# A change to a kernel

A Trainium2 kernel in raw Bass. Each change is traced through the code before it is run; then its result is given, and at the end why.

## The inputs

The reference program's inputs, by name, type and shape:

~~~text
x: float32 [8, 128, 128, 128]
L0_conv_Wq: float32 [128, 128]
L0_conv_bq: float32 [128]
L0_conv_Wk: float32 [128, 128]
L0_conv_bk: float32 [128]
L0_conv_Wv: float32 [128, 128]
L0_conv_bv: float32 [128]
L0_conv_W1: float32 [256, 128]
L0_conv_b1: float32 [256]
L0_conv_W2: float32 [128, 256]
L0_conv_b2: float32 [128]
L1_conv_w_conv1_pw: float32 [128, 128, 1, 1]
L1_conv_b_conv1_pw: float32 [128]
L1_conv_w_conv1_dw: float32 [128, 1, 3, 3]
L1_conv_b_conv1_dw: float32 [128]
L1_conv_w_conv2_g: float32 [16, 8, 3, 3]
L1_conv_b_conv2_g: float32 [16]
L1_conv_w_conv2_pw: float32 [16, 8, 1, 1]
L1_conv_b_conv2_pw: float32 [16]
L1_conv_w_conv211: float32 [16, 128, 1, 1]
L1_conv_b_conv211: float32 [16]
L1_conv_attgamma: float32 [1, 16, 1, 1]
L1_conv_ga1: float32 [1, 128, 1, 1]
L1_conv_selfb: float32 [1, 16, 128]
L1_conv_selfw: float32 [1, 16, 2304]
~~~

## The kernel

This version passes the check below. Parts that the changes do not touch are left out, as marked.

~~~python
from contextlib import ExitStack
import concourse.bass as bass
from concourse import mybir
FP32 = mybir.dt.float32
FP32R = mybir.dt.float32r
ALU = mybir.AluOpType
ACT = mybir.ActivationFunctionType
AXIS_X = mybir.AxisListType.X
C = 128
H = W = 128
GS = 8
WIN = GS * GS
HID = 256
BANK = 512
TILES_PER_IMAGE = H // GS
PAIRS = W // GS // 2
HALF = W // 2
ROWS = 16
BANDS_PER_IMAGE = H // ROWS
PAD = 2
WP = W + 2
XROWS = ROWS + 4
EROWS = ROWS + 2
CHUNK_ROWS = BANK // W
CHUNKS = ROWS // CHUNK_ROWS
PW_CHUNKS = XROWS // CHUNK_ROWS
TAPS = 9
NSET = 16
Q = CHUNKS * TAPS
PRODUCTS = 12
TAP_BUFFERS = 4
HALVES = ((0, 10), (10, 18))
VECTOR_MERGES = tuple(TAPS * j + t for j in range(CHUNKS) for t in (0, 2)) + (4, 22)
POOL_MERGES = tuple(TAPS * j + 6 for j in range(CHUNKS))
OPS = [op for q in range(Q) for op in [("product", q)] + [("merge", q - 2)] * (q - 2 in VECTOR_MERGES)]
OP_COUNT = {op: i + 1 for i, op in enumerate(OPS)}
PARTNERS = {q + 1 for q in VECTOR_MERGES + POOL_MERGES}
TERMS = [q for q in range(Q) if q not in PARTNERS]
VECTOR_TERMS = [q for q in TERMS if q not in POOL_MERGES]
TERM_SLOT = {q: q + (7 if q in POOL_MERGES else 3 if q in VECTOR_MERGES else 1) for q in TERMS}
FIRST_TERM = [min((TERM_SLOT[q], q) for q in TERMS if q // TAPS == j)[1] for j in range(CHUNKS)]
LAST_TERM = [max((TERM_SLOT[q], q) for q in TERMS if q // TAPS == j)[1] for j in range(CHUNKS)]
TERM_COUNT = {q: i + 1 for i, q in enumerate(sorted(VECTOR_TERMS, key=lambda q: (TERM_SLOT[q], q)))}
BACK_SLOTS = [TERM_SLOT[LAST_TERM[j]] + 2 for j in range(CHUNKS)]
ATT_HIGH, ATT_LOW = 23.2, 25
CONV_SLOTS = 18
COEFFICIENT_SLOT = 21
PW_SLOTS = [25, 27, 29, 31, 33]
def at_least(engine, semaphore, value):
    if isinstance(value, int) and value <= 0:
        return
    engine.wait_ge(semaphore, value)
def pipelined(engine, steps, parts, step):
    def peeled(s):
        step([s - k if 0 <= s - k < steps else None for k in range(parts)], s % 2)
    for s in range(4):
        peeled(s)
    with engine.Fori(2, steps // 2) as i:
        for s in range(2):
            step([i * 2 + (s - k) for k in range(parts)], s)
    for s in range(steps, steps + parts - 1):
        peeled(s)
def window_pair(image_rows, pair):
    return image_rows[:, :, 2 * GS * pair:2 * GS * (pair + 1)].rearrange("c h (w v) -> c w h v", w=2)
def score_window(slot, half):
    group, odd = divmod(slot, 2)
    return 4 * group + ((3, 1) if odd else (0, 2))[half]
def windows(in_window_order):
    return in_window_order.rearrange("c w (h v) -> c w h v", v=GS)
def mix_tokens(nc, x, x2, Wq, bq, Wk, bk, Wv, bv, W1, b1, W2, b2):
# ... lines 71 to 73 left out
    with ExitStack() as ctx:
        def sb(name, shape, dt=FP32):
            return ctx.enter_context(nc.sbuf_tensor(name, shape, dt))
        def bank(name, banks=1):
            return ctx.enter_context(nc.psum_tensor(name, [C, banks * BANK], FP32))
        def sem(name):
            return ctx.enter_context(nc.semaphore(name))
        raw = sb("raw", [C, 7, C])
        wT = sb("wT", [C, 7, C])
        ident = sb("ident", [C, C])
        bias_q, bias_k, bias_v, bias_2 = (sb(f"bias_{n}", [C, 1]) for n in "qkv2")
        bias_1 = sb("bias_1", [C, 2])
# ... lines 86 to 100 left out
        xo = [sb(f"xo{p}", [C, GS, W]) for p in range(2)]
        ring = [bank(f"ring{p}") for p in range(2)]
        ps_s = bank("ps_s")
        ps_ta = bank("ps_ta", 2)
        ps_w2 = bank("ps_w2", 2)
        loaded = sem("loaded")
        ident_zero, ident_ready = sem("ident_zero"), sem("ident_ready")
# ... lines 108 to 110 left out
        x_in = [sem(f"x_in{p}") for p in range(2)]
# ... lines 112 to 117 left out
        def input_count(m, p):
            return (m - p) // 2 * 16 + 16 if isinstance(m, int) else (m - p) * 8 + 16
        def half(t, h):
            return t[:, :, HALF * h:HALF * (h + 1)]
        def x_tile(n):
            first = (n % TILES_PER_IMAGE) * GS
            return x[bass.ds(n // TILES_PER_IMAGE, 1), :, bass.ds(first, GS), :].rearrange("b c h w -> (b c) h w")
        def x2_tile(n):
            first = (n % TILES_PER_IMAGE) * GS + PAD
            return x2[bass.ds(n // TILES_PER_IMAGE, 1), :, bass.ds(first, GS), :].rearrange("b c h w -> (b c) h w")
        with nc.Block() as block:
            @block.sync
            def _(sp):
# ... lines 131 to 134 left out
                for m in range(2):
                    sp.dma_start(bias_1[:, m:m + 1], b1[m * C:(m + 1) * C].rearrange("(c a) -> c a", a=1)).then_inc(loaded, 16)
                sp.dma_start(xt[0][:, :, :], x_tile(0)).then_inc(x_in[0], 16)
                sp.dma_start(xt[1][:, :, :], x_tile(1)).then_inc(x_in[1], 16)
                sp.wait_ge(zeros_ready, 1)
                for r in (0, H + PAD):
                    sp.dma_start(x2[:, :, r:r + PAD, :].rearrange("b c h w -> c b (h w)"), zero_rows[:, :, :]).then_inc(zeros_stored, 16)
                def load_and_store(n, p, uses, more=True):
                    if more:
                        sp.wait_ge(x1_ready, 2 * n + 2)
                        sp.dma_start(xt[p][:, :, :], x_tile(n + 2)).then_inc(x_in[p], 16)
                    sp.wait_ge(xo_ready, 2 * n + 2)
                    sp.dma_start(x2_tile(n), xo[p][:, :, :]).then_inc(stored[p], 16)
# ... lines 148 to 156 left out
            def _(pool):
                nc.gpsimd.memset(ident[:, :], 0.0).then_inc(ident_zero, 1)
                pool.wait_ge(ident_zero, 1)
                nc.gpsimd.affine_select(out=ident[:, :], in_=ident[:, :], compare_op=ALU.not_equal, fill=1.0, base=0,
                                        pattern=[[-1, C]], channel_multiplier=1).then_inc(ident_ready, 1)
                nc.gpsimd.memset(zero_rows[:, :, :], 0.0).then_inc(zeros_ready, 1)
                nc.gpsimd.memset(probsT[:, :, :], 0.0).then_inc(zeros_ready, 1)
            @block.tensor
            def _(pe):
                pe.wait_ge(loaded, 16 * 13)
                pe.wait_ge(ident_ready, 1)
                for i in range(7):
                    if i >= 2:
                        pe.wait_ge(wt_ready, i - 1)
                    nc.tensor.matmul(ring[i % 2][:, 0:C], raw[:, i, :], ident[:, :], is_transpose=True,
                                     start=True, stop=True).then_inc(wt_done, 1)
                pe.wait_ge(wt_ready, 7)
                def project(m, p, which):
                    if which == 0:
                        at_least(pe, x_in[p], input_count(m, p))
                    for h in range(2):
                        if which == 0 and isinstance(m, int) and m == 1:
                            pe.wait_ge(qkv_ready, 5 + h)
                        elif which == 0:
                            at_least(pe, gelu_ready, 4 * m - 5 + h)
                        else:
                            pe.wait_ge(qkv_ready, 6 * m + 1 + h)
                        nc.tensor.matmul(ring[h][:, :], wT[:, which, :], half(xt[p], h), start=True, stop=True).then_inc(qkv_done, 1)
                def values(m, p):
                    pe.wait_ge(xw_ready, m + 1)
                    for h in range(2):
                        pe.wait_ge(qkv_ready, 6 * m + 3 + h)
                        for j in range(PAIRS // 2):
                            mm = nc.tensor.matmul(ring[h][:, C * j:C * (j + 1)], xw[:, PAIRS * h + 2 * j:PAIRS * h + 2 * j + 2, :], wT[:, 2, :],
                                                  start=(j == 0), stop=(j == PAIRS // 2 - 1), skip_group_check=True)
                        mm.then_inc(qkv_done, 1)
                def window_scores(m):
                    pe.wait_ge(qkv_ready, 6 * m + 4)
                    at_least(pe, centred, m)
                    for a in range(2):
                        for j in range(PAIRS):
                            w = score_window(j, a)
                            mm = nc.tensor.matmul(ps_s[WIN * a:WIN * (a + 1), WIN * j:WIN * (j + 1)],
                                                  q_sb[:, w, :], k_sb[:, w, :],
                                                  start=(j == 0), stop=(j == PAIRS - 1), skip_group_check=True)
                    mm.then_inc(s_done, 1)
                def transpose_probs(n):
                    pe.wait_ge(probs_ready, n + 1)
                    at_least(pe, x1_ready, 2 * n - 1)
                    for g in range(PAIRS // 2):
                        mm = nc.tensor.matmul(ps_ta[:, C * g:C * (g + 1)], probs[:, 2 * g:2 * g + 2, :], ident[:, :],
                                              is_transpose=True, start=True, stop=True)
                    mm.then_inc(t_done, 1)
                def attend(n, p):
                    pe.wait_ge(probsT_ready, n + 1)
                    pe.wait_ge(qkv_ready, 6 * n + 6)
                    for h in range(2):
                        out = ps_ta[:, BANK * h:BANK * (h + 1)].rearrange("c (h w) -> c h w", h=GS)
                        for j in range(PAIRS // 2):
                            pair = h * PAIRS // 2 + j
                            mm = nc.tensor.matmul(window_pair(out, j), vT[p][:, pair, :], probsT[:, pair, :],
                                                  start=(j == 0), stop=(j == PAIRS // 2 - 1), skip_group_check=True)
                        mm.then_inc(av_done, 1)
                def mlp_up(n, front):
                    pe.wait_ge(x1_ready, 2 * n + 2)
                    for h in range(2):
                        for m in range(2):
# ... lines 224 to 229 left out
                            nc.tensor.matmul(ring[m][:, :], wT[:, 3 + m, :], x1[:, 4 * h:4 * h + 4, :],
                                             start=True, stop=True).then_inc(w1_done, 1)
                def mlp_down(n):
                    for h in range(2):
                        pe.wait_ge(gelu_ready, 4 * n + 2 + 2 * h)
                        at_least(pe, xo_ready, 2 * n - 1 + h)
                        for m in range(2):
                            mm = nc.tensor.matmul(ps_w2[:, BANK * h:BANK * (h + 1)], wT[:, 5 + m, :], hidden[:, h, m, :],
                                                  start=(m == 0), stop=(m == 1))
                        mm.then_inc(w2_done, 1)
                def step(items, p):
                    m, n = items
                    if m is not None:
                        project(m, p, 0)
                        project(m, p, 1)
                    if n is not None:
                        transpose_probs(n)
                    if m is not None:
                        values(m, p)
                    if n is not None:
                        attend(n, 1 - p)
                    if m is not None:
                        window_scores(m)
                    if n is not None:
                        mlp_up(n, m is not None)
                        mlp_down(n)
                pipelined(pe, tiles, 2, step)
            @block.scalar
            def _(act):
                act.wait_ge(loaded, 16 * 13)
                act.wait_ge(zeros_ready, 2)
                def step(items, p):
                    m, n = items
                    if m is not None:
                        at_least(act, s_done, m)
                        for i, (dst, bias) in enumerate(((q_sb, bias_q), (k_sb, bias_k))):
                            for h in range(2):
                                act.wait_ge(qkv_done, 6 * m + 2 * i + h + 1)
                                nc.scalar.activation(windows(dst[:, PAIRS * h:PAIRS * (h + 1), :]),
                                                     ring[h][:, :].rearrange("c (h w v) -> c w h v", h=GS, v=GS),
                                                     ACT.Identity, bias=bias[:, 0:1]).then_inc(qkv_ready, 1)
                    if n is not None:
                        act.wait_ge(t_done, n + 1)
                        at_least(act, av_done, 2 * n)
                        low = ps_ta[WIN:C, 0:BANK].rearrange("l (g b k) -> l g b k", b=2, k=WIN)
                        nc.scalar.activation(probsT[0:WIN, :, 0:WIN], ps_ta[0:WIN, 0:BANK].rearrange("l (j k) -> l j k", k=WIN), ACT.Copy)
                        for b in range(2):
                            a = nc.scalar.activation(probsT[WIN:C, b:PAIRS:2, WIN:C], low[:, :, 1 - b, :], ACT.Copy)
                        a.then_inc(probsT_ready, 1)
                    if m is not None:
                        for h in range(2):
                            act.wait_ge(qkv_done, 6 * m + 5 + h)
                            nc.scalar.activation(vT[p][:, 4 * h:4 * h + 4, :], ring[h][:, :].rearrange("c (h w) -> c h w", h=4),
                                                 ACT.Copy).then_inc(qkv_ready, 1)
                    if n is not None:
                        at_least(act, w2_done, 2 * n)
                        for h in range(2):
                            for i in range(2):
                                act.wait_ge(w1_done, 4 * n + 2 * h + i + 1)
                                nc.scalar.activation(hidden[:, h, i, :], ring[i][:, :], ACT.Gelu,
                                                     bias=bias_1[:, i:i + 1]).then_inc(gelu_ready, 1)
                    if m is not None:
                        act.wait_ge(centred, m + 1)
                        at_least(act, probs_ready, m)
                        nc.scalar.activation(expd[:, :, :], scores[:, :, :], ACT.Exp, scale=scale).then_inc(exp_done, 1)
                pipelined(act, tiles, 2, step)
            @block.vector
            def _(dve):
# ... lines 298 to 300 left out
                def stores_done(n, p):
                    if isinstance(n, int):
                        at_least(dve, stored[p], (n - p) // 2 * 16)
                    else:
                        dve.wait_ge(stored[p], (n - p) * 8)
                def step(items, p):
                    m, n = items
                    if m is not None:
                        dve.wait_ge(x_in[p], input_count(m, p))
                        at_least(dve, qkv_done, 6 * m)
                        nc.vector.tensor_copy(windows(xw[:, :, :]), xt[p][:, :, :].rearrange("c h (w v) -> c w h v", v=GS)).then_inc(xw_ready, 1)
                    if n is not None:
                        at_least(dve, w1_done, 4 * n)
                        at_least(dve, xo_ready, 2 * n)
                        for h in range(2):
                            dve.wait_ge(av_done, 2 * n + h + 1)
                            nc.vector.scalar_tensor_tensor(
                                out=half(x1, h), in0=ps_ta[:, BANK * h:BANK * (h + 1)].rearrange("c (h w) -> c h w", h=GS),
                                scalar=bias_v[:, 0:1], in1=half(xt[1 - p], h), op0=ALU.add, op1=ALU.add).then_inc(x1_ready, 1)
                    if m is not None:
                        s = ps_s[:, :].rearrange("k (j l) -> k j l", l=WIN)
                        dve.wait_ge(s_done, m + 1)
                        nc.vector.reduce_max(row_max[:, :], s, AXIS_X).then_inc(maxed, 1)
                        dve.wait_ge(maxed, m + 1)
                        at_least(dve, exp_done, m)
                        nc.vector.tensor_tensor(scores[:, :, :], s, row_max[:, :].unsqueeze(2).to_broadcast([C, PAIRS, WIN]),
                                                ALU.subtract).then_inc(centred, 1)
                    if n is not None:
                        stores_done(n, 1 - p)
                        for h in range(2):
                            dve.wait_ge(w2_done, 2 * n + h + 1)
                            nc.vector.scalar_tensor_tensor(
                                out=xo[1 - p][:, 4 * h:4 * h + 4, :], in0=ps_w2[:, BANK * h:BANK * (h + 1)].rearrange("c (h w) -> c h w", w=W),
                                scalar=bias_2[:, 0:1], in1=x1[:, 4 * h:4 * h + 4, :], op0=ALU.add, op1=ALU.add).then_inc(xo_ready, 1)
                    if m is not None:
                        dve.wait_ge(exp_done, m + 1)
                        nc.vector.reduce_sum(row_sum[:, :], expd[:, :, :], AXIS_X).then_inc(summed, 1)
                        dve.wait_ge(summed, m + 1)
                        nc.vector.reciprocal(row_inv[:, :], row_sum[:, :]).then_inc(inverted, 1)
                        dve.wait_ge(inverted, m + 1)
                        at_least(dve, t_done, m)
                        nc.vector.tensor_tensor(probs[:, :, :], expd[:, :, :], row_inv[:, :].unsqueeze(2).to_broadcast([C, PAIRS, WIN]),
                                                ALU.mult).then_inc(probs_ready, 1)
                pipelined(dve, tiles, 2, step)
def convolve(nc, x2, out, w_pw, b_pw, w_dw, b_dw, w_g, b_g, w_att, b_att, w_211, b_211, gamma, ga1, selfb, selfw):
    images = out.shape[0]
    bands = images * BANDS_PER_IMAGE
    SLOTS = 2 * TAPS + 1
    with ExitStack() as ctx:
        ctx.enter_context(nc.allow_non_contiguous_dma(reason="small transposed weights"))
        def sb(name, shape, dt=FP32):
            return ctx.enter_context(nc.sbuf_tensor(name, shape, dt))
        def bank(name, banks=1):
            return ctx.enter_context(nc.psum_tensor(name, [C, banks * BANK], FP32))
        def sem(name):
            return ctx.enter_context(nc.semaphore(name))
        ident = sb("ident2", [C, C])
        pw_raw = sb("pw_raw", [C, C])
        pwT = sb("pwT", [C, C])
        bias_pw, bias_dw = sb("bias_pw", [C, 1]), sb("bias_dw", [C, 1])
        dw = sb("dw", [C, TAPS])
# ... lines 362 to 371 left out
        ga_row = sb("ga_row", [C, C])
        basis = sb("basis", [C, SLOTS, C], FP32R)
        flag_top, flag_bottom = sb("flag_top", [C, bands]), sb("flag_bottom", [C, bands])
        bias_top, bias_bottom = sb("bias_top", [C, bands]), sb("bias_bottom", [C, bands])
        xin = [sb(f"xin{p}", [C, XROWS, WP]) for p in range(2)]
        e0 = [sb(f"e0_{p}", [C, XROWS, WP]) for p in range(2)]
        enh = [sb(f"enh{p}", [C, 2, EROWS, WP]) for p in range(2)]
        enh_x = sb("enh_x", [C, ROWS, W])
        tap_sb = [sb(f"tap{i}", [C, HALVES[0][1], W]) for i in range(TAP_BUFFERS)]
        h_sb = sb("h_sb", [C, BANK])
        h_up = sb("h_up", [C, BANK])
        h_prod = sb("h_prod", [C, BANK])
        att_hi = sb("att_hi", [C, BANK], FP32R)
        att_lo = sb("att_lo", [C, BANK], FP32R)
        att = [sb(f"att{p}", [C, CHUNKS, BANK], FP32R) for p in range(2)]
        products = sb("products", [C, PRODUCTS, 2, BANK])
        summedT = [sb(f"summedT{i}", [C, BANK]) for i in range(2)]
        out_sb = sb("out_sb", [C, ROWS, W])
        ps_k = [bank(f"ps_k{i}", 2) for i in range(2)]
        ps_t = [bank(f"ps_t{i}") for i in range(2)]
        ps_f = bank("ps_f")
        ps_m = bank("ps_m")
        loaded, zeroed, ident_ready = sem("loaded2"), sem("zeroed"), sem("ident_ready2")
        mask_step, setup_step, pwT_done, basis_ready = sem("mask_step"), sem("setup_step"), sem("pwT_done"), sem("basis_ready")
        flags_ready = sem("flags_ready")
        x_in = [sem(f"band_in{p}") for p in range(2)]
        pw_done, e0_ready = sem("pw_done"), sem("e0_ready")
        conv_done, h_ready, moved, h_prod_ready = sem("conv_done"), sem("h_ready"), sem("moved"), sem("h_prod_ready")
        att_done, att_hi_ready, att_lo_ready = sem("att_done"), sem("att_hi_ready"), sem("att_lo_ready")
        att_in = [sem(f"att_in{p}") for p in range(2)]
        tap_ready, dw_done, enh_ready, enh_x_ready = sem("tap_ready"), sem("dw_done"), sem("enh_ready"), sem("enh_x_ready")
        swapped = [[sem(f"swapped{p}_{h}") for h in range(2)] for p in range(2)]
        k_done, product_ready, term_done = sem("k_done"), sem("product_ready"), sem("term_done")
        pool_merged, pool_term_done = sem("pool_merged"), sem("pool_term_done")
        sum_done, sumT_ready, back_done, out_ready = sem("sum_done"), sem("sumT_ready"), sem("back_done"), sem("out_ready")
        stored = [sem(f"chunk_stored{j}") for j in range(CHUNKS)]
        LOADS = 7 + CHUNKS * 5 + CHUNKS + 4 * 2
        ring_memory = products[:, :, :, :].rearrange("c a s n -> c (a s n)")
        sw_raw = ring_memory[:, 0:2 * TAPS * C]
        basis_full = ring_memory[:, 2 * TAPS * C:2 * TAPS * C + SLOTS * C].rearrange("c (s n) -> c s n", n=C)
        def rounds(n, p, each):
            return (n - p) // 2 * each if isinstance(n, int) else (n - p) * (each // 2)
        def x_band(n):
            return x2[bass.ds(n // BANDS_PER_IMAGE, 1), :, bass.ds((n % BANDS_PER_IMAGE) * ROWS, XROWS), :].rearrange("b c h w -> (b c) h w")
        def out_chunk(n, j):
            first = (n % BANDS_PER_IMAGE) * ROWS + CHUNK_ROWS * j
            return out[bass.ds(n // BANDS_PER_IMAGE, 1), :, bass.ds(first, CHUNK_ROWS), :].rearrange("b c h w -> (b c) h w")
        with nc.Block() as block:
            @block.sync
            def _(sp):
                sp.wait_ge(zeroed, 1)
                count = [0]
                def load(dst, src):
                    sp.dma_start(dst, src).then_inc(loaded, 16)
                    count[0] += 1
                def column(v):
                    return v.rearrange("(c a) -> c a", a=1)
# ... lines 429 to 448 left out
                def swap_channels(m, p, h):
                    sp.wait_ge(enh_ready, 2 * m + h + 1)
                    lo, hi = HALVES[h]
                    for i in range(2):
                        sp.dma_start(enh[p][i:C:2, 1, lo:hi, :], enh[p][1 - i:C:2, 0, lo:hi, :]).then_inc(swapped[p][h], 16)
                def loads(m, p):
                    at_least(sp, enh_x_ready, m - 1)
                    sp.dma_start(xin[p][:, :, 1:W + 1], x_band(m)).then_inc(x_in[p], 16)
                def attention_rows(m, p):
                    sp.wait_ge(att_hi_ready, m + 1)
                    for block_row, src in ((0, att_hi), (1, att_hi), (2, att_lo), (3, att_lo)):
                        if block_row == 2:
                            sp.wait_ge(att_lo_ready, m + 1)
                        for j in range(CHUNKS):
                            sp.dma_start(att[p][32 * block_row:32 * block_row + NSET, j, :].bitcast(FP32),
                                         src[32 * j:32 * j + NSET, :].bitcast(FP32)).then_inc(att_in[p], 16)
                def store(n, j):
                    sp.wait_ge(out_ready, CHUNKS * n + j + 1)
                    sp.dma_start(out_chunk(n, j), out_sb[:, CHUNK_ROWS * j:CHUNK_ROWS * (j + 1), :]).then_inc(stored[j], 16)
                def step(items, p):
                    l, m, n, o = items
                    b = 1 - p
                    if n is not None:
                        swap_channels(n, p, 1)
                    if o is not None:
                        store(o, CHUNKS - 1)
                    if l is not None:
                        loads(l, p)
                    if n is not None:
                        store(n, 0)
                    if m is not None:
                        swap_channels(m, b, 0)
                        attention_rows(m, b)
                    if n is not None:
                        store(n, 1)
                        store(n, 2)
# ... lines 485 to 488 left out
            def _(pool):
# ... lines 490 to 500 left out
                nc.gpsimd.memset(g_mask[:, :], 1.0)
                nc.gpsimd.memset(ident[:, :], 0.0).then_inc(zeroed, 1)
                pool.wait_ge(zeroed, 1)
                nc.gpsimd.affine_select(out=ident[:, :], in_=ident[:, :], compare_op=ALU.not_equal, fill=1.0, base=0,
                                        pattern=[[-1, C]], channel_multiplier=1).then_inc(ident_ready, 1)
                nc.gpsimd.affine_select(out=g_mask[:, :], in_=g_mask[:, :], compare_op=ALU.is_ge, fill=0.0, base=0,
# ... lines 507 to 515 left out
                def add_tap(m, p, h, t):
                    lo, hi = HALVES[h]
                    add = (TAPS - 1) * h + t - 1
                    pool.wait_ge(tap_ready, 2 * TAPS * m + TAPS * h + t + 1)
                    at_least(pool, dw_done, 2 * (TAPS - 1) * m + add)
                    own = enh[p][:, 0, lo:hi, 1:W + 1]
                    nc.gpsimd.tensor_tensor(own, own, tap_sb[add % TAP_BUFFERS][:, 0:hi - lo, :], ALU.add).then_inc(dw_done, 1)
                def add_input(n, p):
                    pool.wait_ge(dw_done, 2 * (TAPS - 1) * (n + 1))
                    at_least(pool, sum_done, CHUNKS * n)
                    nc.gpsimd.tensor_tensor(enh_x[:, :, :], enh[p][:, 0, 1:ROWS + 1, 1:W + 1],
                                            xin[p][:, 2:ROWS + 2, 1:W + 1], ALU.add).then_inc(enh_x_ready, 1)
                def merge(n, index):
                    q = POOL_MERGES[index]
                    pool.wait_ge(product_ready, len(OPS) * n + OP_COUNT["product", q + 1])
                    lead = products[:, q % PRODUCTS, :, :]
                    nc.gpsimd.tensor_tensor(lead, lead, products[:, (q + 1) % PRODUCTS, :, :], ALU.add).then_inc(pool_merged, 1)
                def step(items, p):
                    l, m, n, o = items
                    b = 1 - p
                    def taps(h, first, last):
                        if m is not None:
                            for t in range(first, last):
                                add_tap(m, b, h, t)
                    if o is not None:
                        merge(o, 3)
                    taps(0, 1, 3)
                    if n is not None:
                        add_input(n, p)
                        merge(n, 0)
                    taps(0, 3, 7)
                    if n is not None:
                        merge(n, 1)
                    taps(0, 7, TAPS)
                    taps(1, 1, 4)
                    if n is not None:
                        merge(n, 2)
                    taps(1, 4, TAPS)
                pipelined(pool, bands, 4, step)
            @block.tensor
            def _(pe):
                pe.wait_ge(loaded, 16 * (LOADS))
                pe.wait_ge(ident_ready, 1)
                nc.tensor.matmul(ps_m[:, 0:C], pw_raw[:, :], ident[:, :], is_transpose=True, start=True, stop=True).then_inc(pwT_done, 1)
                pe.wait_ge(basis_ready, 1)
                def pointwise(m, p, c):
                    if c == 0:
                        pe.wait_ge(x_in[p], rounds(m, p, 16) + 16)
                        at_least(pe, att_lo_ready, m)
                    else:
                        pe.wait_ge(e0_ready, PW_CHUNKS * m + c)
                    nc.tensor.matmul(ps_m[:, :], pwT[:, :], xin[p][:, CHUNK_ROWS * c:CHUNK_ROWS * (c + 1), 1:W + 1],
                                     start=True, stop=True).then_inc(pw_done, 1)
                def group_taps(m, p, first, last):
                    for i in range(first, last):
                        t, j = divmod(i, CHUNKS)
                        if i == 0:
                            pe.wait_ge(e0_ready, PW_CHUNKS * m + PW_CHUNKS)
                        dy, dx = divmod(t, 3)
                        r = 1 + CHUNK_ROWS * j + dy
                        mm = nc.tensor.matmul(ps_m[32 * j:32 * j + 32, :], gT[:, t, :], xin[p][:, r:r + CHUNK_ROWS, dx:dx + W],
                                              start=(t == 0), stop=(t == TAPS - 1))
                        if i == TAPS * CHUNKS - 1:
                            mm.then_inc(conv_done, 1)
                def coefficients(m):
                    pe.wait_ge(h_prod_ready, m + 1)
                    nc.tensor.matmul(ps_m[:, :], attA[:, :, :], h_prod[:, :], start=True, stop=False)
                    nc.tensor.matmul(ps_m[:, :], attB[:, :, :], h_sb[:, :], start=False, stop=True).then_inc(att_done, 1)
                def basis_kernels(n, p, q):
                    j, t = divmod(q, TAPS)
                    if q >= 2:
                        pe.wait_ge(product_ready, len(OPS) * n + OP_COUNT["product", q - 2])
                    else:
                        at_least(pe, product_ready, len(OPS) * (n - 1) + OP_COUNT["product", q + Q - 2])
                    for s in range(2):
                        mm = nc.tensor.matmul(ps_k[q % 2][:, BANK * s:BANK * (s + 1)], basis[:, 2 * t + s, :], att[p][:, j, :],
                                              start=True, stop=True)
                    mm.then_inc(k_done, 1)
                def add_term(n, q):
                    j = q // TAPS
                    if q in POOL_MERGES:
                        pe.wait_ge(pool_merged, len(POOL_MERGES) * n + POOL_MERGES.index(q) + 1)
                    else:
                        kind = "merge" if q in VECTOR_MERGES else "product"
                        pe.wait_ge(product_ready, len(OPS) * n + OP_COUNT[kind, q])
                    if q == FIRST_TERM[j]:
                        at_least(pe, sumT_ready, CHUNKS * n + j - 1)
                    for s in range(2):
                        for r in range(CHUNK_ROWS):
                            mm = nc.tensor.matmul(ps_t[j % 2][:, C * r:C * (r + 1)], products[:, q % PRODUCTS, s, C * r:C * (r + 1)],
                                                  ident[:, :], is_transpose=True, start=(q == FIRST_TERM[j] and s == 0 and r == 0),
                                                  stop=False, skip_group_check=True)
                    mm.then_inc(pool_term_done if q in POOL_MERGES else term_done, 1)
                    if q == LAST_TERM[j]:
                        if j == 0:
                            pe.wait_ge(enh_x_ready, n + 1)
                        for r in range(CHUNK_ROWS):
                            mm = nc.tensor.matmul(ps_t[j % 2][:, C * r:C * (r + 1)], enh_x[:, CHUNK_ROWS * j + r, :], ident[:, :],
                                                  is_transpose=True, start=False, stop=(r == CHUNK_ROWS - 1), skip_group_check=True)
                        mm.then_inc(sum_done, 1)
                def back(n, p, j):
                    at_least(pe, out_ready, CHUNKS * n + j)
                    nc.tensor.matmul(ps_f[:, :], basis[:, SLOTS - 1, :], att[p][:, j, :], start=True, stop=False, skip_group_check=True)
                    pe.wait_ge(sumT_ready, CHUNKS * n + j + 1)
                    for r in range(CHUNK_ROWS):
                        mm = nc.tensor.matmul(ps_f[:, C * r:C * (r + 1)], summedT[j % 2][:, C * r:C * (r + 1)], ident[:, :],
                                              is_transpose=True, start=False, stop=(r == CHUNK_ROWS - 1), skip_group_check=True)
                    mm.then_inc(back_done, 1)
                def step(items, p):
                    l, m, n, o = items
                    b = 1 - p
                    for q in range(Q):
                        if n is not None and q + 2 < Q:
                            basis_kernels(n, p, q + 2)
                        elif m is not None and q + 2 >= Q:
                            if q + 2 == Q:
                                pe.wait_ge(att_in[b], rounds(m, b, 256) + 256)
                            basis_kernels(m, b, q + 2 - Q)
                        for band, parity, slot in ((o, b, q + Q), (n, p, q)):
                            if band is not None:
                                for at in sorted(TERMS, key=lambda at: (TERM_SLOT[at], at)):
                                    if TERM_SLOT[at] == slot:
                                        add_term(band, at)
                                if slot in BACK_SLOTS:
                                    back(band, parity, BACK_SLOTS.index(slot))
                        if m is not None:
                            if q < CONV_SLOTS:
                                group_taps(m, b, 2 * q, 2 * q + 2)
                            if q == COEFFICIENT_SLOT:
                                coefficients(m)
                        if l is not None and q in PW_SLOTS:
                            pointwise(l, p, PW_SLOTS.index(q))
                pipelined(pe, bands, 4, step)
            @block.scalar
            def _(act):
                act.wait_ge(flags_ready, 1)
                def e0_rows(m, p, c):
                    act.wait_ge(pw_done, PW_CHUNKS * m + c + 1)
                    if c == 0:
                        at_least(act, tap_ready, 2 * TAPS * (m - 1))
                    ps = ps_m[:, :].rearrange("c (h w) -> c h w", w=W)
                    pieces = [(0, 4, bias_pw[:, 0:1])]
                    if c == 0:
                        pieces = [(0, 2, bias_top[:, bass.ds(m, 1)]), (2, 4, bias_pw[:, 0:1])]
                    if c == PW_CHUNKS - 1:
                        pieces = [(0, 2, bias_pw[:, 0:1]), (2, 4, bias_bottom[:, bass.ds(m, 1)])]
                    for lo, hi, bias in pieces:
                        a = nc.scalar.activation(e0[p][:, CHUNK_ROWS * c + lo:CHUNK_ROWS * c + hi, 1:W + 1], ps[:, lo:hi, :],
                                                 ACT.Identity, bias=bias)
                    a.then_inc(e0_ready, 1)
                def h_rows(m):
                    act.wait_ge(conv_done, m + 1)
                    nc.scalar.activation(h_sb[:, :], ps_m[:, :], ACT.Identity, bias=bias_h[:, 0:1]).then_inc(h_ready, 1)
                def att_high(m, p):
                    act.wait_ge(att_done, m + 1)
                    if isinstance(m, int) and m == 0:
                        pass
                    else:
                        act.wait_ge(att_in[1 - p], rounds(m - 1, 1 - p, 256) + 256)
                    nc.scalar.activation(att_hi[:, :], ps_m[:, :], ACT.Identity, bias=bias_att[:, 0:1]).then_inc(att_hi_ready, 1)
                def clear_outside(m, p, h):
                    act.wait_ge(dw_done, (TAPS - 1) * (2 * m + h + 1))
                    row, flag = ((0, flag_top), (EROWS - 1, flag_bottom))[h]
                    nc.scalar.activation(enh[p][:, 0, row, 1:W + 1], enh[p][:, 0, row, 1:W + 1], ACT.Copy,
                                         scale=flag[:, bass.ds(m, 1)]).then_inc(enh_ready, 1)
                def sum_out(n, j):
                    act.wait_ge(sum_done, CHUNKS * n + j + 1)
                    at_least(act, back_done, CHUNKS * n + j - 1)
                    nc.scalar.activation(summedT[j % 2][:, :], ps_t[j % 2][:, :], ACT.Copy).then_inc(sumT_ready, 1)
                def chunk_out(n, j):
                    act.wait_ge(back_done, CHUNKS * n + j + 1)
                    at_least(act, stored[j], 16 * n)
                    nc.scalar.activation(out_sb[:, CHUNK_ROWS * j:CHUNK_ROWS * (j + 1), :],
                                         ps_f[:, :].rearrange("c (h w) -> c h w", w=W), ACT.Copy).then_inc(out_ready, 1)
                def tap_product(m, p, h, t):
                    dy, dx = divmod(t, 3)
                    lo, hi = HALVES[h]
                    src = e0[p][:, lo + dy:hi + dy, dx:dx + W]
                    if t == 0:
                        if h == 0:
                            act.wait_ge(e0_ready, PW_CHUNKS * m + PW_CHUNKS)
                            at_least(act, enh_x_ready, m - 1)
                            for swap in swapped[p]:
                                at_least(act, swap, rounds(m, p, 32))
                            at_least(act, product_ready, len(OPS) * (m - 1))
                        nc.scalar.activation(enh[p][:, 0, lo:hi, 1:W + 1], src, ACT.Identity, bias=bias_dw[:, 0:1],
                                             scale=dw[:, 0:1]).then_inc(tap_ready, 1)
                    else:
                        add = (TAPS - 1) * h + t - 1
                        at_least(act, dw_done, 2 * (TAPS - 1) * m + add + 1 - TAP_BUFFERS)
                        nc.scalar.activation(tap_sb[add % TAP_BUFFERS][:, 0:hi - lo, :], src, ACT.Copy, scale=dw[:, t:t + 1]).then_inc(tap_ready, 1)
                TIMES = ([(at, tap_product, 1, (0, t)) for t, at in enumerate((0, 0.1, 2, 3, 10, 12, 13.5, 15, 17))] +
                         [(at, tap_product, 1, (1, t)) for t, at in enumerate((19.5, 20, 21.5, 23, 25, 27.5, 29, 30.5, 32))] +
                         [(TERM_SLOT[LAST_TERM[j]] + 1, sum_out, 2, (j,)) for j in range(CHUNKS)] +
                         [(BACK_SLOTS[j] + 1, chunk_out, 2, (j,)) for j in range(CHUNKS)] +
                         [(at + 1, e0_rows, 0, (c,)) for c, at in enumerate(PW_SLOTS)] +
                         [(CONV_SLOTS + 0.5, h_rows, 1, ()), (ATT_HIGH, att_high, 1, ()),
                          (22, clear_outside, 1, (0,)), (Q + 1, clear_outside, 1, (1,))])
                def step(items, p):
                    for at, action, part, args in sorted(TIMES, key=lambda entry: entry[0] % Q):
                        k = part + (at >= Q)
                        if items[k] is not None:
                            if action in (sum_out, chunk_out, h_rows):
                                action(items[k], *args)
                            else:
                                action(items[k], (p + k) % 2, *args)
                pipelined(act, bands, 4, step)
            @block.vector
            def _(dve):
# ... lines 725 to 734 left out
                for t in range(TAPS):
                    for i in range(2):
                        for s in range(2):
                            col = 2 * TAPS * i + TAPS * (i ^ s) + t
                            nc.vector.tensor_tensor(basis_full[:, 2 * t + s, :].rearrange("n (g i) -> n g i", i=2)[:, :, i:i + 1],
                                                    by_group[:, :, col:col + 1], ga[:, :, i:i + 1], ALU.mult)
                nc.vector.tensor_tensor(basis_full[:, SLOTS - 1, :], sb_raw[:, :], ga_row[:, :], ALU.mult).then_inc(setup_step, 1)
                dve.wait_ge(setup_step, 1)
                nc.vector.tensor_copy(basis[:, :, :], basis_full[:, :, :]).then_inc(setup_step, 1)
                dve.wait_ge(setup_step, 2)
                for r in (32, 96):
                    nc.vector.tensor_tensor(basis[r:r + 32, :, :], basis_full[r:r + 32, :, :], basis[r:r + 32, :, :].bitcast(FP32),
                                            ALU.subtract)
                dve.wait_ge(pwT_done, 1)
                nc.vector.tensor_copy(pwT[:, :], ps_m[:, 0:C]).then_inc(basis_ready, 1)
                def buffer_free(n, q):
                    before, at = (n, q - PRODUCTS) if q >= PRODUCTS else (n - 1, q - PRODUCTS + Q)
                    if at in POOL_MERGES:
                        at_least(dve, pool_term_done, len(POOL_MERGES) * before + POOL_MERGES.index(at) + 1)
                    elif at in VECTOR_TERMS:
                        at_least(dve, term_done, len(VECTOR_TERMS) * before + TERM_COUNT[at])
                    elif at - 1 in POOL_MERGES:
                        at_least(dve, pool_merged, len(POOL_MERGES) * before + POOL_MERGES.index(at - 1) + 1)
                    else:
                        at_least(dve, product_ready, len(OPS) * before + OP_COUNT["merge", at - 1])
                def product(n, p, q):
                    j, t = divmod(q, TAPS)
                    dy, dx = divmod(t, 3)
                    r = CHUNK_ROWS * j + dy
                    dve.wait_ge(k_done, Q * n + q + 1)
                    buffer_free(n, q)
                    nc.vector.tensor_tensor(products[:, q % PRODUCTS, :, :].rearrange("c s (h w) -> c s h w", w=W),
                                            ps_k[q % 2][:, :].rearrange("c (s h w) -> c s h w", s=2, w=W),
                                            enh[p][:, :, r:r + CHUNK_ROWS, dx:dx + W], ALU.mult).then_inc(product_ready, 1)
                def merge(n, q):
                    dve.wait_ge(product_ready, len(OPS) * n + OP_COUNT["product", q + 1])
                    lead = products[:, q % PRODUCTS, :, :]
                    nc.vector.tensor_tensor(lead, lead, products[:, (q + 1) % PRODUCTS, :, :], ALU.add).then_inc(product_ready, 1)
                def step(items, p):
                    l, m, n, o = items
                    for q in range(Q):
                        if m is not None and q == 19:
                            dve.wait_ge(h_ready, m + 1)
                        if n is not None:
                            if q in (0, 2 * TAPS):
                                dve.wait_ge(swapped[p][q > 0], rounds(n, p, 32) + 32)
                            product(n, p, q)
                            if ("merge", q - 2) in OPS:
                                merge(n, q - 2)
                        if m is not None:
                            if q == 19:
                                nc.vector.stream_shuffle(h_up[:, :], h_sb[:, :],
                                                         [(i + NSET // 2) % 32 for i in range(32)]).then_inc(moved, 1)
                            if q == 20:
                                dve.wait_ge(moved, m + 1)
                                nc.vector.tensor_tensor(h_prod[:, :], h_sb[:, :], h_up[:, :], ALU.mult).then_inc(h_prod_ready, 1)
                            if q == ATT_LOW:
                                dve.wait_ge(att_hi_ready, m + 1)
                                nc.vector.scalar_tensor_tensor(out=att_lo[:, :], in0=ps_m[:, :], scalar=bias_att[:, 0:1],
                                                               in1=att_hi[:, :].bitcast(FP32), op0=ALU.add,
                                                               op1=ALU.subtract).then_inc(att_lo_ready, 1)
                pipelined(dve, bands, 4, step)
def build(nc, x, Wq, bq, Wk, bk, Wv, bv, W1, b1, W2, b2, w_pw, b_pw, w_dw, b_dw, w_g, b_g, w_att, b_att,
          w_211, b_211, gamma, ga1, selfb, selfw, out):
    scratch = nc.dram_tensor("layer0_out", (x.shape[0], C, H + 2 * PAD, W), FP32, kind="Internal").ap()
    mix_tokens(nc, x, scratch, Wq, bq, Wk, bk, Wv, bv, W1, b1, W2, b2)
    convolve(nc, scratch, out, w_pw, b_pw, w_dw, b_dw, w_g, b_g, w_att, b_att, w_211, b_211, gamma, ga1, selfb, selfw)
_INPUTS = ["x", "L0_conv_Wq", "L0_conv_bq", "L0_conv_Wk", "L0_conv_bk", "L0_conv_Wv", "L0_conv_bv", "L0_conv_W1",
# ... lines 803 to 805 left out
def kernel(**inputs):
    import numpy as np
    import concourse.bacc as bacc
    from concourse.bass_utils import run_bass_kernel_spmd
    nc = bacc.Bacc("TRN2", target_bir_lowering=False, num_devices=1)
    arrays, args = {}, []
    for name in _INPUTS:
        a = np.ascontiguousarray(inputs[name])
        arrays[f"in_{name}"] = a
        args.append(nc.dram_tensor(f"in_{name}", a.shape, mybir.dt.from_np(a.dtype), kind="ExternalInput").ap())
    out = nc.dram_tensor("out", inputs["x"].shape, FP32, kind="ExternalOutput").ap()
# ... lines 817 to 820 left out
~~~

## The check

Each version is built for the chip and then run in the instruction-level simulator with its race detector on. The run must end, and the outputs must be finite and agree with the reference within bounds. A version can fail by a data race, a semaphore race, a deadlock, NaN or inf, wrong values, a read of memory that it has not written, or a refusal by the build. The simulator fills memory that was never written with NaN and refuses most reads of bytes that still belong to an earlier tile.

## Change 1, to the kernel above

~~~diff
--- before.py
+++ after.py
@@ -30,22 +30,23 @@
 PRODUCTS = 12
 TAP_BUFFERS = 4
 HALVES = ((0, 10), (10, 18))
-VECTOR_MERGES = tuple(TAPS * j + t for j in range(CHUNKS) for t in (0, 2)) + (4, 22)
-POOL_MERGES = tuple(TAPS * j + 6 for j in range(CHUNKS))
+VECTOR_MERGES = (0, 2, 9, 11, 18, 20, 27, 29, 4, 22)
+POOL_MERGES = (6, 15, 24, 33)
 OPS = [op for q in range(Q) for op in [("product", q)] + [("merge", q - 2)] * (q - 2 in VECTOR_MERGES)]
 OP_COUNT = {op: i + 1 for i, op in enumerate(OPS)}
 PARTNERS = {q + 1 for q in VECTOR_MERGES + POOL_MERGES}
 TERMS = [q for q in range(Q) if q not in PARTNERS]
 VECTOR_TERMS = [q for q in TERMS if q not in POOL_MERGES]
-TERM_SLOT = {q: q + (7 if q in POOL_MERGES else 3 if q in VECTOR_MERGES else 1) for q in TERMS}
+TERM_SLOT = dict(zip(TERMS, (5, 9, 11, 18, 12, 16, 19, 19, 19, 22, 21, 21, 25, 26, 31, 28, 30, 36, 37, 37, 42, 39)))
 FIRST_TERM = [min((TERM_SLOT[q], q) for q in TERMS if q // TAPS == j)[1] for j in range(CHUNKS)]
 LAST_TERM = [max((TERM_SLOT[q], q) for q in TERMS if q // TAPS == j)[1] for j in range(CHUNKS)]
 TERM_COUNT = {q: i + 1 for i, q in enumerate(sorted(VECTOR_TERMS, key=lambda q: (TERM_SLOT[q], q)))}
-BACK_SLOTS = [TERM_SLOT[LAST_TERM[j]] + 2 for j in range(CHUNKS)]
-ATT_HIGH, ATT_LOW = 23.2, 25
-CONV_SLOTS = 18
-COEFFICIENT_SLOT = 21
-PW_SLOTS = [25, 27, 29, 31, 33]
+BACK_SLOTS = [20, 24, 33, 46]
+SHUFFLE_SLOT = 20
+ATT_HIGH, ATT_LOW = 24.5, 26
+CONV_SLOTS = [2, 2, 3, 3, 4, 4, 5, 5, 8, 10, 10, 12, 12, 12, 13, 14, 15, 17]
+COEFFICIENT_SLOT = 23
+PW_SLOTS = [27, 29, 30, 32, 34]
 def at_least(engine, semaphore, value):
     if isinstance(value, int) and value <= 0:
         return
@@ -639,8 +640,9 @@
                                 if slot in BACK_SLOTS:
                                     back(band, parity, BACK_SLOTS.index(slot))
                         if m is not None:
-                            if q < CONV_SLOTS:
-                                group_taps(m, b, 2 * q, 2 * q + 2)
+                            for k, at in enumerate(CONV_SLOTS):
+                                if at == q:
+                                    group_taps(m, b, 2 * k, 2 * k + 2)
                             if q == COEFFICIENT_SLOT:
                                 coefficients(m)
                         if l is not None and q in PW_SLOTS:
@@ -709,7 +711,7 @@
                          [(TERM_SLOT[LAST_TERM[j]] + 1, sum_out, 2, (j,)) for j in range(CHUNKS)] +
                          [(BACK_SLOTS[j] + 1, chunk_out, 2, (j,)) for j in range(CHUNKS)] +
                          [(at + 1, e0_rows, 0, (c,)) for c, at in enumerate(PW_SLOTS)] +
-                         [(CONV_SLOTS + 0.5, h_rows, 1, ()), (ATT_HIGH, att_high, 1, ()),
+                         [(CONV_SLOTS[-1] + 0.5, h_rows, 1, ()), (ATT_HIGH, att_high, 1, ()),
                           (22, clear_outside, 1, (0,)), (Q + 1, clear_outside, 1, (1,))])
                 def step(items, p):
                     for at, action, part, args in sorted(TIMES, key=lambda entry: entry[0] % Q):
@@ -773,7 +775,7 @@
                 def step(items, p):
                     l, m, n, o = items
                     for q in range(Q):
-                        if m is not None and q == 19:
+                        if m is not None and q == SHUFFLE_SLOT:
                             dve.wait_ge(h_ready, m + 1)
                         if n is not None:
                             if q in (0, 2 * TAPS):
@@ -782,10 +784,10 @@
                             if ("merge", q - 2) in OPS:
                                 merge(n, q - 2)
                         if m is not None:
-                            if q == 19:
+                            if q == SHUFFLE_SLOT:
                                 nc.vector.stream_shuffle(h_up[:, :], h_sb[:, :],
                                                          [(i + NSET // 2) % 32 for i in range(32)]).then_inc(moved, 1)
-                            if q == 20:
+                            if q == SHUFFLE_SLOT + 1:
                                 dve.wait_ge(moved, m + 1)
                                 nc.vector.tensor_tensor(h_prod[:, :], h_sb[:, :], h_up[:, :], ALU.mult).then_inc(h_prod_ready, 1)
                             if q == ATT_LOW:
~~~

### Trace

1. The diff, hunk by hunk.
 - Constants: `VECTOR_MERGES` and `POOL_MERGES` become literals. `TERM_SLOT` becomes a table of 22 values (when PE transposes `products` into `ps_t`; semaphores `term_done`, `pool_term_done`). `BACK_SLOTS` becomes [20, 24, 33, 46] (`ps_f`, `summedT`, `att`). `SHUFFLE_SLOT` is new. `ATT_HIGH`/`ATT_LOW`, `CONV_SLOTS`, `COEFFICIENT_SLOT` and `PW_SLOTS` move (all `ps_m`).
 - PE step: `group_taps` is issued from the list, pair `k` at slot `CONV_SLOTS[k]`.
 - ACT: `h_rows` goes to `CONV_SLOTS[-1] + 0.5` = 17.5.
 - DVE: the `h_ready` wait and the shuffle move from slot 19 to 20, `h_prod` from 20 to 21.

2. Merge literals. The old expression gives (0, 2, 9, 11, 18, 20, 27, 29, 4, 22) and (6, 15, 24, 33). The new tuples are identical, order included, so `OPS`, `OP_COUNT` and `POOL_MERGES.index` stay as they were.

3. `TERM_SLOT` by hand. `PARTNERS` is {1, 3, 5, 7, 10, 12, 16, 19, 21, 23, 25, 28, 30, 34}. `TERMS` is 0, 2, 4, 6, 8, 9, 11, 13, 14, 15, 17, 18, 20, 22, 24, 26, 27, 29, 31, 32, 33, 35, which is 22 entries for 22 values. The map is:
 - chunk 0: 0→5, 2→9, 4→11, 6→18, 8→12
 - chunk 1: 9→16, 11→19, 13→19, 14→19, 15→22, 17→21
 - chunk 2: 18→21, 20→25, 22→26, 24→31, 26→28
 - chunk 3: 27→30, 29→36, 31→37, 32→37, 33→42, 35→39
 `FIRST_TERM` is [0, 9, 18, 27] and `LAST_TERM` is [6, 15, 24, 33].

4. Can two chunks meet in one `ps_t` bank? Chunk 2 opens `ps_t[0]` at slot 21 behind `at_least(pe, sumT_ready, CHUNKS * n + j - 1)`, that is 4n+1. `sum_out` of chunk 0 sits at 19. Chunk 3 opens `ps_t[1]` at 30 and needs 4n+2, from `sum_out` at 23. The next band's chunk 0 opens at 41 counted from this band and needs this band's chunk 2, at 32. Its chunk 1 opens at 52, and this band's chunk 3 is copied at 43. The `sumT_ready` wait closes each case.

5. The ring of products. `PRODUCTS = 12`, so product q writes the buffer of q-12. Its guard for a pool merge is `at_least(dve, pool_term_done, len(POOL_MERGES) * before + POOL_MERGES.index(at) + 1)`. On PE, slot s begins with `basis_kernels(n, p, q + 2)`, whose wait is `pe.wait_ge(product_ready, len(OPS) * n + OP_COUNT["product", q - 2])` in its own q. At slot s that is product s. Terms of slot s are issued after it. Question: is every term issued in a slot that DVE can reach without it? The term of `at` must be in a slot below at+12.

6. The table against at+12: 0: 5<12. 2: 9<14. 4: 11<16. 6: 18 against 18. 8: 12<20. 9: 16<21. 11: 19<23. 13 and 14: 19<25. 15: 22<27. 17: 21<29. 18: 21<30. 20: 25<32. 22: 26<34. 24: 31<36. 26: 28<38. 27: 30<39. 29: 36<41. 31 and 32: 37<43. 33: 42<45. 35: 39<47. Only term 6 is equal, where the former rule gave 6+7 = 13.

7. Term 6 on band 0, in numbers. DVE finishes products 0 to 17 and merges 0, 2, 4, 9 and 11 (merge 11 at q = 13). That makes 18 + 5 = 23 increments of `product_ready`. At q = 18 it calls `product(0, p, 18)`. `k_done` >= 19 is met, since PE issued those kernels at slot 16. Then `buffer_free(0, 18)` has `before, at = (0, 6)`, and 6 is in `POOL_MERGES`, so DVE waits for `pool_term_done` >= 1.

8. Who raises it? Only `mm.then_inc(pool_term_done if q in POOL_MERGES else term_done, 1)`, and 6 is the first pool term by slot. PE at slot 18 first runs `basis_kernels(0, p, 20)`, which waits for `product_ready` >= `OP_COUNT["product", 18]` = 19 + 5 = 24. The semaphore holds 23. The line `if TERM_SLOT[at] == slot:` for term 6 comes after that wait in PE's stream.

9. Could something else break the circle? `product_ready` is incremented only by DVE's `product` and `merge`, and the next DVE operation is product 18 itself. Pool's merge of 6 raises `pool_merged`, a different semaphore. The other pair of the PE loop, `(o, b, q + Q)`, has `o` as None while band 0 is `n`. A wait holds back the later instructions of its own queue, so term 6 cannot pass the wait of kernel 20. PE waits on DVE and DVE on PE.

10. `ps_m` remainder. `CONV_SLOTS` holds 18 pairs, so taps 0 to 35 are all issued, the last at slot 17. `h_rows` waits `conv_done`, the shuffle waits `h_ready`, and the product at 21 waits `moved`. `coefficients` at 23 waits `h_prod_ready`. `att_lo` at 26 waits `att_hi_ready`, and `pointwise` at 27 waits `at_least(pe, att_lo_ready, m)`. For band l = m+1 that value covers band m. The first tap group waits for all five `e0_ready`. Nothing open here.

11. `back`. Chunk 3 now reads `att[b]` at slot 10 of the following step. The rewrite of `att[b]` in that step comes from `attention_rows`, behind `att_hi_ready`, `att_done` and `coefficients` at slot 23. The Trainium skill on TensorE states that matmuls start and complete in program order, so the read precedes the rewrite. `summedT` is guarded by `at_least(act, back_done, CHUNKS * n + j - 1)`: chunk 2 at 32 needs back 1 of the count, issued at 20. Closed.

12. Left-out code: part of the kernel and of `mlp_up` is not printed. It touches neither `pool_term_done` in PE's term loop nor the two waits quoted.

13. Weighing. The other moved places are ordered by waits. The circle in steps 7 to 9 is met on every schedule, on the first band that reaches product 18, and no race stands ahead of it in the traced lines. The forecast is a hang of PE and DVE in `convolve`.

Verdict before the run: it deadlocks (chance of passing: 2 in 100).

### Result

The version deadlocked.

~~~text
DeadlockException: Deadlock detected!
simulate(): machine quiescent with 49 timeline(s) still parked — deadlock:
  core 0 I-1248: parked on SemWait { wait: SyncWait { sync_type: semaphore, id: 166, ant_name: Some("out_ready"), wait_mode: sem_ge_imm, wait_value: Some(1), wait_reg: None }, receive_overhead_ns: 0 }
  core 0 I-1703: parked on SemWait { wait: SyncWait { sync_type: semaphore, id: 150, ant_name: Some("tap_ready"), wait_mode: sem_ge_imm, wait_value: Some(29), wait_reg: None }, receive_overhead_ns: 8 }
  core 0 I-2359: parked on SemWait { wait: SyncWait { sync_type: semaphore, id: 159, ant_name: Some("product_ready"), wait_mode: sem_ge_imm, wait_value: Some(24), wait_reg: None }, receive_overhead_ns: 29 }
~~~

## Trying a fix

Steps 7 to 9 found this: `product_ready` 24 is PE's wait before kernel 20, `out_ready` 1 is SP's `store(0, 0)`, `tap_ready` 29 Pool's `add_tap`. Term 6 must precede that wait; slot 17 is its last usable place, and the other table entries already fit.

~~~diff
--- before.py
+++ after.py
@@ -38,5 +38,5 @@
 TERMS = [q for q in range(Q) if q not in PARTNERS]
 VECTOR_TERMS = [q for q in TERMS if q not in POOL_MERGES]
-TERM_SLOT = dict(zip(TERMS, (5, 9, 11, 18, 12, 16, 19, 19, 19, 22, 21, 21, 25, 26, 31, 28, 30, 36, 37, 37, 42, 39)))
+TERM_SLOT = dict(zip(TERMS, (5, 9, 11, 17, 12, 16, 19, 19, 19, 22, 21, 21, 25, 26, 31, 28, 30, 36, 37, 37, 42, 39)))
 FIRST_TERM = [min((TERM_SLOT[q], q) for q in TERMS if q // TAPS == j)[1] for j in range(CHUNKS)]
 LAST_TERM = [max((TERM_SLOT[q], q) for q in TERMS if q // TAPS == j)[1] for j in range(CHUNKS)]
~~~

At slot 17 PE's wait on `product_ready` is only for product 17, which DVE finishes before it asks for term 6. Pool's first merge needs product 7 and the earlier band's sums, closed at slot 42, so it arrives in time. `sum_out` of chunk 0 moves to 18, after `h_rows` at 17.5 and before `back` at 20. `LAST_TERM` stays [6, 15, 24, 33]. The remaining risk is a second circle or race hidden by the hang, above all among the moved `ps_m` places. Chance of passing: 90 in 100.

The patched version passed the check.

The run confirms that moving term 6 from slot 18 to 17 cures the hang, and that no second circle or race among the moved `ps_m` places shows in the simulator; the patched version was not run on a chip. The patch adds no wait. It gives up one slot of delay for term 6, and chunk 0's `sum_out` moves with it from 19 to 18. The other moved places stay; no other entry needs mending.

## Why change 1 failed

The rule comes from the code: a term must sit in a slot below its index plus `PRODUCTS`, because each PE slot first waits for DVE's product of that slot, and at index plus `PRODUCTS` that product waits for the term. Before the change the offsets were 1, 3 and 7, all below 12. A chip would likely hang too (not run): the Trainium skill on hangs names unsatisfiable semaphore waits as a cause.

The trace in hindsight. The forecast was right. Steps 6 to 9 decided it, and they hold. The three printed lines show PE's side of the circle; DVE's wait for `pool_term_done` is not among them and is read from the code. Step 12 says of unprinted lines that they do not touch the two waits, which rests on lines left out; the hang and its cure by one table entry support it. The closures of steps 10 and 11 for `ps_m` and `att` were not settled by the first run, which stopped early; the patched version keeps those places and passed in the simulator.

To carry over. When issue slots are replaced by a table over a ring of buffers, check each consumer's slot against its index plus the ring size, counting the wait that stands earlier in the same slot of the consumer's queue; equality already deadlocks here.
